# A change to a kernel

A Trainium2 kernel in raw Bass. Each change is traced through the code before it is run; then its result is given, and at the end why.

## The inputs

From the reference program:

~~~python
kernel_name = 'mk_prb_d2_jaxref_r8_45b87c'
~~~

The reference program's inputs, by name, type and shape:

~~~text
L0_attn_x: float32 [16, 512, 128]
L0_attn_Wq: float32 [128, 128]
L0_attn_Wk: float32 [128, 128]
L0_attn_Wv: float32 [128, 128]
L0_attn_Wo: float32 [128, 128]
L0_attn_rel: float32 [16, 129]
L0_attn_ln_gamma: float32 [128]
L0_attn_ln_beta: float32 [128]
L0_ffn_norm1_w: float32 [128]
L0_ffn_norm2_w: float32 [128]
L0_ffn_Wq: float32 [128, 128]
L0_ffn_Wdkv: float32 [64, 128]
L0_ffn_Wuk: float32 [128, 64]
L0_ffn_Wuv: float32 [128, 64]
L0_ffn_Wo: float32 [128, 128]
L0_ffn_ln_g: float32 [64]
L0_ffn_ln_b: float32 [64]
L0_ffn_gate_w: float32 [4, 128]
L0_ffn_gate_b: float32 [4]
L0_ffn_W1: float32 [4, 512, 128]
L0_ffn_b1: float32 [4, 512]
L0_ffn_W2: float32 [4, 128, 512]
L0_ffn_b2: float32 [4, 128]
L1_attn_W1: float32 [256, 128]
L1_attn_b1: float32 [256]
L1_attn_W2: float32 [128, 256]
L1_attn_b2: float32 [128]
L1_attn_Wq: float32 [128, 128]
L1_attn_Wk: float32 [128, 128]
L1_attn_Wv: float32 [128, 128]
L1_attn_Wo: float32 [128, 128]
L1_ffn_gate_w: float32 [32, 128]
L1_ffn_gate_bias: float32 [32]
L1_ffn_w_gate: float32 [32, 64, 128]
L1_ffn_w_up: float32 [32, 64, 128]
L1_ffn_w_down: float32 [32, 128, 64]
L1_ffn_sh_gate: float32 [128, 128]
L1_ffn_sh_up: float32 [128, 128]
L1_ffn_sh_down: float32 [128, 128]
~~~

## The kernel

This version passes the check below. Parts that the changes do not touch are left out, as marked.

~~~python
import concourse.bass as bass
from concourse import mybir
from contextlib import ExitStack
import numpy as np
F32 = mybir.dt.float32
BF16 = mybir.dt.bfloat16
ALU = mybir.AluOpType
ACT = mybir.ActivationFunctionType
AX = mybir.AxisListType
T, D, H, DH = 512, 128, 16, 8
TT = T // 128
HID0, E0 = 2048, 4
E1, TOPK, GROUPS, TOPG = 32, 8, 8, 4
HT = HID0 // 128
MASKED = -1e30
CONSTANTS = [-0.5, 0.5, 1e-5, 1e-6, 1.0, -1.0, 1.0 / D]
RSQ8 = float(1.0 / np.sqrt(8.0))
UNITS = [(0, 0), (1, 0), (1, 1), (0, 1), (2, 0), (2, 1)]
CAUSAL_STEPS = [[(0, 0)], [(1, 0), (3, 384)], [(2, 0)]]
FULL_STEPS = [[(k, 0)] for k in range(4)]
def steps_of(a):
    return FULL_STEPS if a == 2 else CAUSAL_STEPS
def first_query(a, kt):
    return 0 if a == 2 else 128 * kt
def step_width(a, s):
    return sum(T - first_query(a, kt) for kt, _ in steps_of(a)[s])
def max_items(u):
    return [("mx", u, hl, qt) for hl in range(8) for qt in range(TT)]
def exp_items(u):
    s_n = len(steps_of(UNITS[u][0]))
    out = []
    for n in range(2 * s_n):
        out += [("st", u, n // s_n, pair, n % s_n) for pair in range(2)]
        if n >= 2 and (n - 1) % s_n == 0:
            out.append(("fin", u, (n - 2) // s_n))
        if n >= 1:
            out.append(("pv", u, (n - 1) // s_n, (n - 1) % s_n))
    return out + [("pv", u, 1, s_n - 1), ("fin", u, 1)]
def merged(exps, maxes, lead=0, tail=0):
    end = len(exps) - tail
    out, m = list(exps[:lead]), 0
    for n, item in enumerate(exps[lead:end]):
        out.append(item)
        upto = (n + 1) * len(maxes) // (end - lead)
        out += maxes[m:upto]
        m = upto
    return out, list(exps[end:])
def beside(u, maxes, lead, tail):
    out, rest = merged(exp_items(u), maxes, lead, tail)
    return out + [("mrow", (u + 1) % 6)] + rest
def experts0(lo, hi):
    chunks = [[("moe0", lo)]] + [[("moe0", n), ("down0", n - 1)] for n in range(lo + 1, hi)]
    return chunks + [[("down0", hi - 1)]]
def with_experts(exps, first, last):
    before, beside_pv, behind = experts0(0, first), experts0(first, last), experts0(last, HT // 2)
    out = sum(before[:-1], []) + exps[:2] + before[-1]
    for item in exps[2:]:
        out.append(item)
        if item[0] == "pv" and beside_pv:
            out += beside_pv.pop(0)
    return out + sum(behind, [])
def experts1(n, maxes):
    return [("moe1", n)] + maxes[:2] + [("down1", n - 1 if n else HT)] + maxes[2:] + [("comb", n)]
def later(items, *moves):
    out = list(items)
    for item, by in moves:
        n = out.index(item)
        out.insert(n + by, out.pop(n))
    return out
def spread(items, others, first, every):
    out, rest = [], list(others)
    for n, item in enumerate(items):
        out.append(item)
        if n >= first and (n - first) % every == 0 and rest:
            out.append(rest.pop(0))
    return out + rest
TAIL = 8
MX0, MX3, MX4 = max_items(0), max_items(3), max_items(4)
NORM = [("ln", 0), ("xn", 0)]
PROJECT = [("zT", 0), ("qk0", 0), ("v0", 0), ("latln", 0), ("q1", 0), ("latn", 0), ("q1hi", 0), ("latT", 0),
           ("k1", 0), ("k1hi", 0)]
CHOICE = (MX3[16:18] + [("woT", 1)] + MX3[18:20] + [("wo", 1)] + MX3[20:26] + [("z2T", 0)] + MX3[26:28]
          + [("gate0", 0)] + MX3[28:31] + [("ohT", 0)] + MX3[31:] + [("mrow", 3)])
EARLY1, MX4_A_TILE = 5, 3
EXPERTS1 = [("moe1", HT), ("combT", 0)]
for n in range(HT):
    EXPERTS1 += [NORM[0]] if n == HT - 5 else []
    EXPERTS1 += [NORM[1]] if n == HT - 2 else []
    EXPERTS1 += experts1(n, MX4[max(0, MX4_A_TILE * (n - EARLY1)):max(0, MX4_A_TILE * (n - EARLY1 + 1))])
EXPERTS1 += [("mrow", 4), ("down1", HT - 1), ("y1", 0)]
OPENING = NORM + PROJECT + MX0 + [("mrow", 0)]
LAYER0 = (spread(beside(0, max_items(1), 8, TAIL), [("v1", 0)], 1, 1) + beside(1, max_items(2), 5, TAIL)
          + sum(merged(exp_items(2), MX3[:16], 5), []) + CHOICE + with_experts(exp_items(3), 3, 6))
LAYER0 += [("wo", 0), ("y0", 0)]
LAYER0 = later(LAYER0, (("mrow", 1), 2), (("fin", 0, 1), 2), (("mrow", 2), 2), (("fin", 1, 1), 2), (("mrow", 3), 1),
               (("fin", 3, 1), 1))
LAYER0.insert(LAYER0.index(("fin", 1, 0)), ("x", 0))
LAYER0.insert(LAYER0.index(("down0", HT // 2 - 2)), ("woT", 0))
LAYER1 = (EXPERTS1 + spread(beside(4, max_items(5), 0, TAIL), PROJECT, 0, 5)
          + beside(5, MX0, 8, TAIL) + [("woT", 2), ("wo", 2)])
LAYER1 = later(LAYER1, (("mrow", 5), 2), (("fin", 4, 1), 2), (("mrow", 0), 2))
PROJECTED = ["hT", "hid", "met", "vT", "qk2", "v2"]
SMALLS = ["fin", "mrow", "woT", "wo", "z2T", "gate0", "ohT", "y0", "combT", "y1", "latT"]
def of(kinds, items):
    return [i for i in items if i[0] in kinds]
BLOCKS = ((0, 1, 2, 0, 1, 0), (0, 1, 2, 1, 2, 2))
PART_ROWS = 8 * len(BLOCKS[0])
STORED = 16 * 2 * len(BLOCKS[0])
LOADED = 16 * 4
class Uses:
    def __init__(self, ring, maxima, small, pv, tiles, **others):
        self.ring, self.maxima, self.small, self.pv, self.tiles = (
            {k: n for n, k in enumerate(x)} for x in (ring, maxima, small, pv, tiles))
        self.pv_order = pv
        self.raised = dict(
            ring_full=len(ring), ring_free0=2 * ((len(ring) + 1) // 2), ring_free1=2 * (len(ring) // 2),
            max_full=len(maxima), max_free0=(len(maxima) + 1) // 2, max_free1=len(maxima) // 2,
            small_full=len(small), small_free=len(small), pv_free=len(pv), probs_used=len(tiles), **others)
RINGS = ["zT", "qk0", "v0", "q1", "k1", "v1", "st", "moe0", "moe1"]
BEFORE = Uses(
    of(RINGS, OPENING), of(["mx"], OPENING), of(SMALLS, OPENING), [], [],
    x_in=16, out_done=0, stats=2, rstd=2, xn=1, za=1, zb=1, lat=1, hi=4, parts=4, scr_w=2 * STORED,
    stk0=LOADED, stk1=0, nmax0=64, nmax1=0, nmax_parts=1, roped=2, acc=0, ssq=0, z2=0, onehot=0, squares=0,
    vrow=0, logm=0, lns=0, metric=0, x0=0, comb=0, comb_hi=0, combS=0, silu=0, dve=3, pool=14)
TURN = Uses(
# ... lines 126 to 130 left out
    x_in=16, out_done=16, stats=3, rstd=4, xn=2, za=1, zb=1, lat=1, hi=6, parts=6, scr_w=3 * STORED,
# ... lines 132 to 139 left out
PRIMED = ("ring_full", "ring_free0", "ring_free1", "max_free0", "max_free1", "small_free", "pv_free",
          "probs_used")
def layers_kernel(nc, batches, x, out, w0, w1, w1k, w2, m0_up, m0_down, m0_b2, m0_gate, m1_gate_w,
# ... lines 143 to 145 left out
    scr = nc.dram_tensor("scratch_parts", (3, 2, H, PART_ROWS + 2, T), BF16, kind="Internal").ap()
    ctx = ExitStack()
    with ctx:
        def sb(name, shape, dt=F32):
            return ctx.enter_context(nc.sbuf_tensor(name, shape, dt))
        W0 = sb("W0", [128, 4, 128])
        W1 = sb("W1", [128, 448])
        W1k = sb("W1k", [64, 3, 128])
        W2 = sb("W2", [128, 8, 128])
        up0 = sb("up0", [128, HT, 128])
        down0 = sb("down0", [128, HT, 128])
        b2row = sb("b2row", [128, 128])
        gate0 = sb("gate0", [128, E0])
        gw1 = sb("gw1", [128, HT, 128])
        uw1 = sb("uw1", [128, HT, 128])
        dw1 = sb("dw1", [128, HT, 128])
        shared = sb("shared", [128, 3, 128])
        router = sb("router", [128, E1])
        col = sb("col", [128, cols.shape[1]])
        rowc = sb("rowc", [128, rows.shape[1]])
        cosT = sb("cosT", [128, T])
        sinT = sb("sinT", [128, T])
        ident = sb("ident", [128, 128])
        identb = sb("identb", [128, 128], BF16)
        causT = sb("causT", [128, 128], BF16)
        causS = sb("causS", [128, 128], BF16)
        sel0 = sb("sel0", [128, E0, 128], BF16)
        sel1 = sb("sel1", [128, HT, 128], BF16)
        biasT = sb("biasT", [128, 3, H, 256], BF16)
        biasS = sb("biasS", [128, 2, H, 256], BF16)
        qst = sb("qst", [128, 2, 8, T], BF16)
        kst = sb("kst", [128, 2, 4, T], BF16)
        q3 = sb("q3", [128, 3, T], BF16)
# ... lines 179 to 181 left out
        probs = sb("probs", [128, 4, 2, T])
        wk = [sb(f"wk{n}", [128, T]) for n in range(6)]
        h1 = sb("h1", [128, 2, T])
        xt, xn, acc = sb("xt", [128, TT, 128]), sb("xn", [128, TT, 128]), sb("acc", [128, TT, 128])
        za, zb = sb("za", [128, TT, 128]), sb("zb", [128, TT, 128])
        otok, oT, oq = sb("otok", [128, TT, 128]), sb("oT", [128, T]), sb("oq", [128, T])
        x2 = sb("x2", [128, TT, 128])
# ... lines 189 to 197 left out
        const = sb("const", [128, len(CONSTANTS), TT])
# ... lines 199 to 209 left out
        PS = ctx.enter_context(nc.psum_tensor("PS", [128, 8, T], F32))
        PVB, SMB = 4, 7
        SM = PS[:, SMB, :]
        SM_rows = SM.rearrange("p (t c) -> p t c", t=TT)
        PVT = PS[:, PVB, :]
        ACC0 = PS[:, 5 + TURN.maxima["acc0"] % 2, :]
        z2T, hT, vT, hmT, latT = zaT, zaT, zbT, t1, rk
        sem = {n: ctx.enter_context(nc.semaphore(n)) for n in per}
        loads = ctx.enter_context(nc.semaphore("loads"))
        built = ctx.enter_context(nc.semaphore("built"))
        rel_in = ctx.enter_context(nc.semaphore("rel_in"))
        bias = ctx.enter_context(nc.semaphore("bias"))
        block = ctx.enter_context(nc.Block())
        gamma, beta, norm1, norm2, ln_g, ln_b, b2m, eta, mu0 = (col[:, n:n + 1] for n in range(9))
        b1m = [col[:, 9 + n:10 + n] for n in range(2)]
        rel_far = [col[:, 11 + n:12 + n] for n in range(H)]
        b1e = [col[:, 27 + n:28 + n] for n in range(HT)]
        gate_b, tie_w = rowc[:, 0:E0], rowc[:, E0:2 * E0]
        gate_bias = rowc[:, 8:8 + E1]
        earlier = rowc[:, 40:40 + GROUPS * GROUPS].rearrange("p (a b) -> p a b", a=GROUPS)
        LOADS = [(W0, w0), (W1, w1), (W1k, w1k), (W2, w2), (up0, m0_up), (down0, m0_down),
                 (gate0, m0_gate), (gw1, m1_gate_w), (uw1, m1_up_w), (dw1, m1_down_w), (shared, m1_shared),
                 (router, m1_router), (col, cols), (rowc, rows), (cosT, rope_cos), (sinT, rope_sin),
                 (ident, eye), (identb, eye_b), (causT, causal_t), (causS, causal_s), (sel0, pick0),
                 (sel1, pick1)]
        N_LOADS = 16 * (len(LOADS) + 8)
        def token_outputs(a):
            return zb if a == 0 else otok
        def rows_of(t, n):
            return t[:, n * 128:(n + 1) * 128]
        def at(it, name, n):
            n += name in PRIMED
            return n if it is None else it * per[name] + (before[name] + n)
        def stack_ready(it, now, u):
            name = f"stk{u % 2}"
            return sem[name], at(it, name, now.nth_stack[u] * LOADED)
        def nmax_ready(it, n, slot):
            name = f"nmax{slot}"
            return sem[name], at(it, name, 64 * n)
        def silu_place(n):
            return 0 if n == HT else n + 1
        def unfused(engine):
            n = 0 if engine is nc.vector else 1
            engine.tensor_tensor(spare[:, n:n + 1], const[:, 0, 0:1], const[:, 0, 0:1], ALU.mult)
        def stack_freed(now, u):
            if u == 1 or now is BEFORE:
                return 0
            had = 4 if u == 0 else u - 2
            return now.ring[("st", had, 1, 1, len(steps_of(UNITS[had][0])) - 1)] + 1
        @block.sync
        def _(sp):
            for t, d in LOADS:
                sp.dma_start(t[:], d).then_inc(loads, 16)
            sp.wait_ge(built, 4)
            sp.dma_start(b2row[0:E0, :], m0_b2).then_inc(loads, 16)
            for s in range(2):
                for g in range(2):
                    sp.dma_start(kst[64 * g + 48:64 * g + 50, s], ones2).then_inc(loads, 16)
            for a in range(3):
                sp.dma_start(scr[a, 0, :, PART_ROWS:], zeros2).then_inc(loads, 16)
            tab = probs[:].rearrange("p a b t -> p (a b t)")
            sp.dma_start(tab, rel_t).then_inc(rel_in, 16)
            sp.dma_start(h1[:, 0, 0:256], mask_t).then_inc(rel_in, 16)
            sp.dma_start(h1[:, 1, 0:256], mask_s).then_inc(rel_in, 16)
            sp.wait_ge(bias, H + 5)
            sp.dma_start(tab, rel_s).then_inc(rel_in, 16)
            now, it = BEFORE, None
            def store_parts(a):
                def blocks(n, parts):
                    for block, part in enumerate(BLOCKS[n]):
                        if part in parts:
                            sp.dma_start(scr[a, n, :, 8 * block:8 * block + 8], (q3, k3)[n][:, part, :])\
                                .then_inc(sem["scr_w"], 16)
                q, k = (0, (0,), (1, 2)), (1, (2,), (0, 1))
                if a == 2:
                    first_parts, other_parts, seen = ((k, 1), (q, 2)), ((k, 1), (q, 2)), 0
                else:
                    first_parts, other_parts, seen = ((q, 1), (k, 2)), ((q, 1), (k, 2)), 2 * a
                hi, parts = (0, 0) if a == 2 else (now.first["hi"] + seen, now.first["parts"] + seen)
                for (n, first, _), count in first_parts:
                    sp.wait_ge(sem["hi"], at(it, "hi", hi + count))
                    blocks(n, first)
                for (n, _, others), count in other_parts:
                    sp.wait_ge(sem["parts"], at(it, "parts", parts + count))
                    blocks(n, others)
            def load_stack(u):
                a, hf = UNITS[u]
                s = u % 2
                name = sem[f"stk{s}"]
                if now is BEFORE or u == 4:
                    sp.wait_ge(sem["scr_w"], at(it, "scr_w", STORED))
                elif u != 5:
                    sp.wait_ge(sem["ring_full"], at(it, "ring_full", stack_freed(now, u)))
                for n, (t, rows_n) in enumerate(((qst, PART_ROWS + 2), (kst, PART_ROWS))):
                    src = scr[a, n, 8 * hf:8 * hf + 8, 0:rows_n].rearrange("(p g) r t -> g r p t", g=2)
                    for g in range(2):
                        dst = t[:, s, g::2] if n == 0 else t[:, s]
                        sp.dma_start(dst[64 * g:64 * g + rows_n], src[g]).then_inc(name, 16)
            def load_nmax(u, stored=None):
                s = u % 2
                sp.wait_ge(sem["small_free"], at(it, "small_free", now.small[("mrow", u)] + 1))
                for g in range(2):
                    for part in range(2):
                        sp.dma_start(qst[64 * g + 48 + part:64 * g + 49 + part, s, g::2],
                                     nmrow[8 * part + g:8 * part + 8:2, :]).then_inc(sem[f"nmax{s}"], 16)
                    if stored is not None and g == 0:
                        sp.wait_ge(sem["scr_w"], at(it, "scr_w", stored))
            store_parts(0)
            load_stack(0)
            store_parts(1)
            load_nmax(0, stored=2 * STORED)
            with sp.Fori(0, batches) as it:
                now = TURN
                load_stack(1)
# ... lines 324 to 336 left out
                load_nmax(0, stored=3 * STORED)
            sp.wait_ge(sem["nmax0"], before["nmax0"] + batches * per["nmax0"])
            sp.wait_ge(sem["scr_w"], before["scr_w"] + batches * per["scr_w"])
        @block.tensor
        def _(pe):
            pe.wait_ge(loads, N_LOADS)
            pe.wait_ge(bias, 2 * H + 8)
            pe.wait_ge(built, 6)
            now, it = BEFORE, None
            def claim_ring(key):
                n = now.ring[key]
                pe.wait_ge(sem[f"ring_free{n % 2}"], at(it, f"ring_free{n % 2}", 2 * (n // 2)))
                return 2 * (n % 2)
            def claim_max(key):
                n = now.maxima[key]
                pe.wait_ge(sem[f"max_free{n % 2}"], at(it, f"max_free{n % 2}", n // 2))
                return 5 + n % 2
            def claim_small(key):
                pe.wait_ge(sem["small_free"], at(it, "small_free", now.small[key]))
            def drained(*keys):
                for slot in range(2):
                    last = max((now.ring[key] for key in keys if now.ring[key] % 2 == slot), default=None)
                    if last is not None:
                        pe.wait_ge(sem[f"ring_free{slot}"], at(it, f"ring_free{slot}", 2 * (last // 2) + 2))
            def transposes(dst, src, n=TT, width=128):
                for t in range(n):
                    mm = nc.tensor.transpose(dst[0:width, t * 128:(t + 1) * 128], src[:, t, :], ident[:])
                return mm
            def by_rows(dst, lhs, rhs, width=128, k=128):
                for t in range(TT):
                    mm = nc.tensor.matmul(dst[:, t * width:(t + 1) * width], rows_of(lhs, t)[0:k], rhs,
                                          start=True, stop=True)
                return mm
            def row_max(u, hl, qt):
# ... lines 371 to 375 left out
                                      kst[:, s, hl // 2, 0:keys], start=True, stop=(a == 2))
                if a == 0:
                    w = min(256, keys)
                    for part in range(2):
                        mm = nc.tensor.matmul(PS[:, b, keys - w:keys], identb[:], biasS[:, part, h, 256 - w:256],
                                              start=False, stop=(part == 1))
                elif a == 1:
                    mm = nc.tensor.matmul(PS[:, b, keys - 128:keys], identb[:], causS[:], start=False, stop=True)
                mm.then_inc(sem["max_full"], 1)
# ... lines 385 to 420 left out
            def attend(items):
                for item in items:
# ... lines 423 to 542 left out
                    elif kind == "moe1":
# ... lines 544 to 546 left out
                        nc.tensor.matmul(PS[:, b, :], gw, hT, start=True, stop=True)
                        nc.tensor.matmul(PS[:, b + 1, :], uw, hT, start=True, stop=True).then_inc(sem["ring_full"], 1)
                    elif kind == "comb":
                        if item[1] == 0:
                            pe.wait_ge(sem["combS"], at(it, "combS", 1))
                        b = claim_max(item)
                        nc.tensor.matmul(PS[:, b, :], sel1[:, item[1], :], combS[:], start=True, stop=True)\
                            .then_inc(sem["max_full"], 1)
                    elif kind == "down1":
                        n = item[1]
                        if n == HT:
                            drained(("moe1", n))
                            pe.wait_ge(sem["pv_free"], at(it, "pv_free", now.pv["acc1"]))
                        else:
                            c = now.maxima[("comb", n)]
                            pe.wait_ge(sem[f"max_free{c % 2}"], at(it, f"max_free{c % 2}", c // 2 + 1))
                        lhs = shared[:, 2, :] if n == HT else dw1[:, n, :]
                        nc.tensor.matmul(PVT, lhs, probs[:, now.tiles[("moe1", n)] % 4, 0, :], start=(n == HT),
                                         stop=(n == HT - 1))\
                            .then_inc(sem["probs_used"], 1)
            attend(OPENING)
            with pe.Fori(0, batches) as it:
                now = TURN
                attend(LAYER0)
                b = claim_ring("hT")
                pe.wait_ge(sem["xn"], at(it, "xn", 1))
                transposes(PS[:, b, :], xn).then_inc(sem["ring_full"], 1)
                drained("hT")
                claim_small("gate1")
                by_rows(SM, hT, router[:], width=E1).then_inc(sem["small_full"], 1)
                b = claim_ring("hid")
                for i in range(2):
# ... lines 579 to 585 left out
                b = claim_ring("vT")
                pe.wait_ge(sem["vrow"], at(it, "vrow", 1))
                transposes(PS[:, b, :], zb).then_inc(sem["ring_full"], 1)
                drained("vT")
# ... lines 590 to 593 left out
                b = claim_ring("v2")
                by_rows(PS[:, b, :], vT, W2[:, 2, :]).then_inc(sem["ring_full"], 1)
                attend(LAYER1)
        @block.scalar
        def _(act):
            act.wait_ge(loads, N_LOADS)
            act.wait_ge(built, 6)
            tab = probs[:].rearrange("p a b t -> p (a b t)").rearrange("p (h c) -> p h c", h=H)
            act.wait_ge(bias, H)
            act.activation(biasT[:, 0], tab, ACT.Copy).then_inc(bias, 1)
            act.wait_ge(bias, 2 * H + 5)
            act.activation(biasS[:, 0], tab, ACT.Copy).then_inc(bias, 1)
            act.dma_start(xt[:], x[0].rearrange("(t p) c -> p t c", p=128)).then_inc(sem["x_in"], 16)
            now, it = BEFORE, None
            def full(key):
                act.wait_ge(sem["ring_full"], at(it, "ring_full", now.ring[key] + 1))
                return 2 * (now.ring[key] % 2), sem[f"ring_free{now.ring[key] % 2}"]
            def small(key):
                act.wait_ge(sem["small_full"], at(it, "small_full", now.small[key] + 1))
            def by_token(dst, src, scale):
                for t in range(TT):
                    last = act.activation(dst[:, t, :], src[:, t, :], ACT.Copy, scale=scale[:, t:t + 1])
                return last
            def v_columns(v):
                return v[:].rearrange("p t h c -> p (t h) c")[:, :, 0:DH]
            def v_source(b):
                return PS[:, b, :].rearrange("p (n d) -> p n d", d=DH)
            def attend(items):
                for item in items:
                    kind, u = item[0], item[1]
# ... lines 624 to 627 left out
                    elif kind == "zT":
                        b, free = full(item)
                        act.activation(zaT, PS[:, b, :], ACT.Identity, scale=gamma, bias=beta).then_inc(free, 1)
                        act.activation(zbT, PS[:, b + 1, :], ACT.Copy, scale=norm1).then_inc(free, 1)
                    elif kind == "qk0":
# ... lines 633 to 644 left out
                        act.wait_ge(sem["parts"], at(it, "parts", now.first["parts"] + 2))
# ... lines 646 to 656 left out
                        act.dma_start(xt[:], x[it + 1].rearrange("(t p) c -> p t c", p=128)).then_inc(sem["x_in"], 16)
# ... lines 658 to 707 left out
                    elif kind == "y0":
                        act.wait_ge(sem["probs_used"], at(it, "probs_used", now.tiles[("moe0", HT // 2 - 1)] + 1))
                        act.activation(t2, ACC0, ACT.Copy).then_inc(sem["max_free%d" % (now.maxima["acc0"] % 2)], 1)
                    elif kind == "combT":
                        small(item)
                        act.activation(combS[0:E1], SM[0:E1], ACT.Copy).then_inc(sem["comb_hi"], 1)
                    elif kind == "moe1":
                        p = silu_place(item[1])
# ... lines 716 to 725 left out
                    elif kind == "y1":
                        act.wait_ge(sem["probs_used"], at(it, "probs_used", now.tiles[("moe1", HT - 1)] + 1))
                        act.activation(t2, PVT, ACT.Copy).then_inc(sem["pv_free"], 1)
            attend(OPENING)
            with act.Fori(0, batches) as it:
                now = TURN
                attend(LAYER0)
                b, free = full("hT")
                act.activation(hT, PS[:, b, :], ACT.Copy).then_inc(free, 1)
                act.activation(hmT, PS[:, b, :], ACT.Identity, bias=mu0).then_inc(free, 1)
                small("gate1")
                act.activation(lg[:, 0].rearrange("p t e -> p (t e)"), SM[:, 0:TT * E1], ACT.Exp, scale=-1.0)\
                    .then_inc(sem["small_free"], 1)
                b, free = full("hid")
                for i in range(2):
                    act.activation(h1[:, i, :], PS[:, b + i, :], ACT.Tanh, bias=b1m[i]).then_inc(free, 1)
                b, free = full("met")
                act.activation(t1, PS[:, b, :], ACT.Tanh, bias=b2m).then_inc(free, 2)
                act.wait_ge(sem["logm"], at(it, "logm", 1))
                act.activation(st[:, 10, :], st[:, 9, :], ACT.Ln).then_inc(sem["lns"], 1)
                b, free = full("vT")
                act.activation(vT, PS[:, b, :], ACT.Copy).then_inc(free, 2)
                b, _ = full("qk2")
                act.wait_ge(sem["scr_w"], at(it, "scr_w", 0))
                act.activation(k3[:, 2, :], PS[:, b + 1, :], ACT.Copy).then_inc(sem["hi"], 1)
                act.wait_ge(sem["metric"], at(it, "metric", 1))
                act.activation(q3[:, 0, :], qf, ACT.Copy).then_inc(sem["hi"], 1)
                b, free = full("v2")
                act.activation(v_columns(vb), v_source(b), ACT.Copy).then_inc(free, 2)
                attend(LAYER1)
            act.wait_ge(sem["x_in"], batches * 16 + 16)
        @block.vector
        def _(dve):
            count = [0]
            tab = probs[:].rearrange("p a b t -> p (a b t)").rearrange("p (h c) -> p h c", h=H)
            dve.wait_ge(loads, N_LOADS)
            for n, (parts, mask) in enumerate(((biasT, h1[:, 0, 0:256]), (biasS, h1[:, 1, 0:256]))):
                dve.wait_ge(rel_in, 48 + 16 * n)
                base = n * (H + 5)
                for h in range(H):
                    dve.scalar_tensor_tensor(tab[:, h, :], tab[:, h, :], rel_far[h], mask,
                                             ALU.subtract, ALU.add).then_inc(bias, 1)
                dve.wait_ge(bias, base + H + 1)
                dve.tensor_tensor(tab, tab, parts[:, 0], ALU.subtract).then_inc(bias, 1)
                dve.wait_ge(bias, base + H + 2)
                if n == 0:
                    dve.tensor_copy(parts[:, 1], tab).then_inc(bias, 1)
                    dve.wait_ge(bias, base + H + 3)
                    dve.tensor_tensor(parts[:, 2], tab, parts[:, 1], ALU.subtract).then_inc(bias, 2)
                    dve.wait_ge(bias, base + H + 5)
                else:
                    dve.tensor_copy(parts[:, 1], tab).then_inc(bias, 1)
                    dve.wait_ge(bias, base + H + 3)
            now, it = BEFORE, None
            def step(instruction):
                count[0] += 1
                instruction.then_inc(sem["dve"], 1)
                dve.wait_ge(sem["dve"], at(it, "dve", count[0]))
            def full(key):
                dve.wait_ge(sem["ring_full"], at(it, "ring_full", now.ring[key] + 1))
                return 2 * (now.ring[key] % 2), sem[f"ring_free{now.ring[key] % 2}"]
            def small(key):
                dve.wait_ge(sem["small_full"], at(it, "small_full", now.small[key] + 1))
            def statistics(src, width=128):
                for t in range(TT):
                    last = dve.bn_stats(bst[:, t, :], src[:, t, 0:width])
                step(last)
                unfused(nc.vector)
                for t in range(TT):
                    last = dve.bn_aggr(mv[:, t, :], bst[:, t, :])
                last.then_inc(sem["stats"], 1)
            def normalise(dst, src, rstd):
                for t in range(TT):
                    last = dve.tensor_scalar(dst[:, t, :], src[:, t, :], mv[:, t, 0:1], rstd[:, t:t + 1],
                                             ALU.subtract, ALU.mult)
                return last
            def attend(items):
                for item in items:
                    kind, u = item[0], item[1]
                    if kind == "ln":
                        dve.wait_ge(sem["x_in"], at(it, "x_in", 16))
# ... lines 807 to 891 left out
                    elif kind == "combT":
# ... lines 893 to 896 left out
                        step(dve.tensor_copy(penT[0:E1], rq[0:E1]))
                        dve.tensor_tensor(combS[64:96], rq[0:E1], penT[0:E1], ALU.subtract).then_inc(sem["combS"], 1)
                    elif kind == "comb" or item == ("moe1", HT):
                        n = item[1]
# ... lines 901 to 904 left out
                        if n == HT:
                            dve.wait_ge(sem["probs_used"], at(it, "probs_used", m - 3))
                            dve.tensor_tensor(probs[:, m % 4, 0, :], s, PS[:, b + 1, :], ALU.mult).then_inc(free, 2)
                            continue
                        dve.tensor_tensor(s, s, PS[:, b + 1, :], ALU.mult).then_inc(free, 2)
# ... lines 910 to 915 left out
                    elif kind == "y1":
                        small(item)
                        dve.tensor_tensor(acc[:], acc[:], SM_rows, ALU.add).then_inc(sem["small_free"], 1)
            attend(OPENING)
            counted_before["dve"], count[0] = count[0], 0
            with dve.Fori(0, batches) as it:
                now = TURN
# ... lines 923 to 987 left out
                dve.wait_ge(sem["hi"], at(it, "hi", 1))
                dve.tensor_tensor(rk, PS[:, b + 1, :], k3[:, 2, :], ALU.subtract).then_inc(free, 2)
                attend(LAYER1)
                dve.wait_ge(sem["x0"], at(it, "x0", 1))
# ... lines 992 to 995 left out
        @block.gpsimd
        def _(pool):
            count = [0]
            pool.memset(qst[:], 0.0).then_inc(built, 1)
            pool.memset(kst[:], 0.0).then_inc(built, 1)
            pool.memset(b2row[:], 0.0).then_inc(built, 1)
            for n, c in enumerate(CONSTANTS):
                last = pool.memset(const[:, n, :], c)
            last.then_inc(built, 1)
            for t in (va, vb):
                pool.memset(t[:], 0.0)
            pool.memset(ohT[:], 0.0)
            pool.memset(penT[:], 0.0)
            pool.memset(combS[:], 0.0)
            pool.memset(st[:], 0.0).then_inc(built, 1)
            pool.wait_ge(built, 5)
            for t in (va, vb):
                last = pool.memset(t[:].rearrange("p t h c -> p (t h) c")[:, :, DH:DH + 1], 1.0)
            last.then_inc(built, 1)
            pool.wait_ge(built, 6)
            for name in PRIMED:
                pool.sem_inc(sem[name], 1)
            now, it = BEFORE, None
            def step(instruction):
                count[0] += 1
                instruction.then_inc(sem["pool"], 1)
                pool.wait_ge(sem["pool"], at(it, "pool", count[0]))
            def with_constant(dst, src, op, c):
                return pool.tensor_tensor(dst, src, const[:, CONSTANTS.index(c), :], op)
            def add(dst, src, c):
                return with_constant(dst, src, ALU.add, c)
            def at_least(dst, src, c):
                unfused(nc.gpsimd)
                return pool.tensor_scalar(dst, src, c, None, ALU.max)
            def power(dst, src, c):
                return with_constant(dst, src, ALU.pow, c)
            def sum_power(dst, src, c, exponent):
                step(add(dst, src, c))
                return power(dst, dst, exponent)
            def parts(dst, mid, lo, rest):
                unfused(nc.gpsimd)
                step(pool.tensor_copy(dst[:, mid, :], rest))
                pool.tensor_tensor(dst[:, lo, :], rest, dst[:, mid, :], ALU.subtract)\
                    .then_inc(sem["parts"], 1)
            S = [st[:, n, :] for n in range(16)]
# ... lines 1041 to 1111 left out
def _host(x):
# ... lines 1113 to 1122 left out
    w2 = t(i["L1_attn_W2"])
    w1 = t(i["L1_attn_W1"])
# ... lines 1125 to 1132 left out
    cols = [i["L0_attn_ln_gamma"], i["L0_attn_ln_beta"], i["L0_ffn_norm1_w"], i["L0_ffn_norm2_w"],
            pad(i["L0_ffn_ln_g"]), pad(i["L0_ffn_ln_b"]), i["L1_attn_b2"], eta, mu,
            i["L1_attn_b1"][:128], i["L1_attn_b1"][128:]]
# ... lines 1136 to 1138 left out
    rows = np.concatenate([i["L0_ffn_gate_b"], np.arange(E0, 0, -1).astype(f), i["L1_ffn_gate_bias"], tri])
# ... lines 1140 to 1143 left out
    pick0 = np.zeros((128, E0, 128), f)
    for e in range(E0):
        pick0[e, e] = 1
    pick1 = np.zeros((128, HT, 128), f)
    for n in range(HT):
        for part in range(3):
# ... lines 1150 to 1152 left out
    return dict(
        x=con(np.concatenate([i["L0_attn_x"], np.zeros((1, T, D), f)])),
        w0=stack(*(t(i["L0_attn_" + n]) for n in ("Wq", "Wk", "Wv", "Wo"))),
        w1=con(np.concatenate([mq, mq[:, swap], t(i["L0_ffn_Wdkv"]), t(i["L0_ffn_Wo"])], 1)),
        w1k=stack(uk, uk[:, swap], t(i["L0_ffn_Wuv"])),
        w2=stack(*(t(i["L1_attn_" + n]) for n in ("Wq", "Wk", "Wv", "Wo")), w1[:, :128], w1[:, 128:],
                 w2[:128], w2[128:]),
        m0_up=con(t(i["L0_ffn_W1"].reshape(HID0, D)).reshape(D, HT, 128)),
        m0_down=tiles(i["L0_ffn_W2"].transpose(0, 2, 1).reshape(HID0, D)),
        m0_b2=con(i["L0_ffn_b2"]), m0_gate=con(t(i["L0_ffn_gate_w"])),
        m1_gate_w=con(t(i["L1_ffn_w_gate"].reshape(HID0, D)).reshape(D, HT, 128)),
        m1_up_w=con(t(i["L1_ffn_w_up"].reshape(HID0, D)).reshape(D, HT, 128)),
        m1_down_w=tiles(i["L1_ffn_w_down"].transpose(0, 2, 1).reshape(HID0, D)),
        m1_shared=stack(*(t(i["L1_ffn_" + n]) for n in ("sh_gate", "sh_up", "sh_down"))),
        m1_router=con(t(i["L1_ffn_gate_w"])),
        cols=con(np.stack(cols, 1)), rows=con(np.broadcast_to(rows, (128, rows.shape[0]))),
        rel_t=con(rel[:, np.clip(c - p, 0, far)].transpose(1, 0, 2).reshape(128, -1)),
        rel_s=con(rel[:, np.clip(128 + p - c, 0, far)].transpose(1, 0, 2).reshape(128, -1)),
        mask_t=np.where(c < p, MASKED, 0).astype(f), mask_s=np.where(c > 128 + p, MASKED, 0).astype(f),
        causal_t=np.where(sq[None] < sq[:, None], MASKED, 0).astype(bf),
        causal_s=np.where(sq[None] > sq[:, None], MASKED, 0).astype(bf),
        rope_cos=con(np.tile(np.concatenate([cos, cos]), (H, 1))),
        rope_sin=con(np.tile(np.concatenate([-sin, sin]), (H, 1))),
        eye=np.eye(128, dtype=f), eye_b=np.eye(128).astype(bf), pick0=pick0.astype(bf), pick1=pick1.astype(bf),
        ones2=np.ones((2, 4, T), bf), zeros2=np.zeros((H, 2, T), bf),
    )
def kernel(**inputs):
    from concourse import bacc as _bacc
    from concourse.bass_utils import run_bass_kernel_spmd as _run
    nc = _bacc.Bacc("TRN2", target_bir_lowering=False, num_devices=1)
    arrays = _host(inputs)
    b = arrays["x"].shape[0] - 1
    args = {n: nc.dram_tensor(f"in_{n}", a.shape, mybir.dt.from_np(a.dtype), kind="ExternalInput").ap()
            for n, a in arrays.items()}
    out = nc.dram_tensor("out_0", (b, T, D), F32, kind="ExternalOutput").ap()
    layers_kernel(nc, b, out=out, before=BEFORE.raised, per=TURN.raised, **args)
    r = _run(nc, [{f"in_{n}": a for n, a in arrays.items()}], core_ids=[0])
    return r.results[0]["out_0"]
~~~

## The check

Each version is built for the chip and then run in the instruction-level simulator with its race detector on. The run must end, and the outputs must be finite and agree with the reference within bounds. A version can fail by a data race, a semaphore race, a deadlock, NaN or inf, wrong values, a read of memory that it has not written, or a refusal by the build. The simulator fills memory that was never written with NaN and refuses most reads of bytes that still belong to an earlier tile.

## Change 1, to the kernel above

~~~diff
--- before.py
+++ after.py
@@ -45,8 +45,8 @@
         out += maxes[m:upto]
         m = upto
     return out, list(exps[end:])
-def beside(u, maxes, lead, tail):
-    out, rest = merged(exp_items(u), maxes, lead, tail)
+def beside(u, maxes):
+    out, rest = merged(exp_items(u), maxes, LEADS[u], TAILS[u])
     return out + [("mrow", (u + 1) % 6)] + rest
 def experts0(lo, hi):
     chunks = [[("moe0", lo)]] + [[("moe0", n), ("down0", n - 1)] for n in range(lo + 1, hi)]
@@ -74,30 +74,32 @@
         if n >= first and (n - first) % every == 0 and rest:
             out.append(rest.pop(0))
     return out + rest
-TAIL = 8
+LEADS = {0: 4, 1: 4, 2: 4, 4: 0, 5: 4}
+TAILS = {0: 8, 1: 8, 4: 8, 5: 7}
 MX0, MX3, MX4 = max_items(0), max_items(3), max_items(4)
 NORM = [("ln", 0), ("xn", 0)]
 PROJECT = [("zT", 0), ("qk0", 0), ("v0", 0), ("latln", 0), ("q1", 0), ("latn", 0), ("q1hi", 0), ("latT", 0),
            ("k1", 0), ("k1hi", 0)]
 CHOICE = (MX3[16:18] + [("woT", 1)] + MX3[18:20] + [("wo", 1)] + MX3[20:26] + [("z2T", 0)] + MX3[26:28]
           + [("gate0", 0)] + MX3[28:31] + [("ohT", 0)] + MX3[31:] + [("mrow", 3)])
-EARLY1, MX4_A_TILE = 5, 3
+EARLY1, MX4_A_TILE = 4, 3
 EXPERTS1 = [("moe1", HT), ("combT", 0)]
 for n in range(HT):
     EXPERTS1 += [NORM[0]] if n == HT - 5 else []
     EXPERTS1 += [NORM[1]] if n == HT - 2 else []
     EXPERTS1 += experts1(n, MX4[max(0, MX4_A_TILE * (n - EARLY1)):max(0, MX4_A_TILE * (n - EARLY1 + 1))])
 EXPERTS1 += [("mrow", 4), ("down1", HT - 1), ("y1", 0)]
-OPENING = NORM + PROJECT + MX0 + [("mrow", 0)]
-LAYER0 = (spread(beside(0, max_items(1), 8, TAIL), [("v1", 0)], 1, 1) + beside(1, max_items(2), 5, TAIL)
-          + sum(merged(exp_items(2), MX3[:16], 5), []) + CHOICE + with_experts(exp_items(3), 3, 6))
+FIRST_STAGE, FIRST_MAXIMA = NORM + PROJECT, MX0 + [("mrow", 0)]
+OPENING = FIRST_STAGE + FIRST_MAXIMA
+LAYER0 = (spread(beside(0, max_items(1)), [("v1", 0)], 1, 1) + beside(1, max_items(2))
+          + sum(merged(exp_items(2), MX3[:16], LEADS[2]), []) + CHOICE + with_experts(exp_items(3), 3, 6))
 LAYER0 += [("wo", 0), ("y0", 0)]
 LAYER0 = later(LAYER0, (("mrow", 1), 2), (("fin", 0, 1), 2), (("mrow", 2), 2), (("fin", 1, 1), 2), (("mrow", 3), 1),
                (("fin", 3, 1), 1))
 LAYER0.insert(LAYER0.index(("fin", 1, 0)), ("x", 0))
 LAYER0.insert(LAYER0.index(("down0", HT // 2 - 2)), ("woT", 0))
-LAYER1 = (EXPERTS1 + spread(beside(4, max_items(5), 0, TAIL), PROJECT, 0, 5)
-          + beside(5, MX0, 8, TAIL) + [("woT", 2), ("wo", 2)])
+LAYER1 = (EXPERTS1 + spread(beside(4, max_items(5)), PROJECT, 0, 3)
+          + beside(5, MX0) + [("woT", 2), ("wo", 2)])
 LAYER1 = later(LAYER1, (("mrow", 5), 2), (("fin", 4, 1), 2), (("mrow", 0), 2))
 PROJECTED = ["hT", "hid", "met", "vT", "qk2", "v2"]
 SMALLS = ["fin", "mrow", "woT", "wo", "z2T", "gate0", "ohT", "y0", "combT", "y1", "latT"]
@@ -172,7 +174,7 @@
         sel0 = sb("sel0", [128, E0, 128], BF16)
         sel1 = sb("sel1", [128, HT, 128], BF16)
         biasT = sb("biasT", [128, 3, H, 256], BF16)
-        biasS = sb("biasS", [128, 2, H, 256], BF16)
+        biasS = sb("biasS", [128, H, 256], BF16)
         qst = sb("qst", [128, 2, 8, T], BF16)
         kst = sb("kst", [128, 2, 4, T], BF16)
         q3 = sb("q3", [128, 3, T], BF16)
@@ -219,6 +221,7 @@
         built = ctx.enter_context(nc.semaphore("built"))
         rel_in = ctx.enter_context(nc.semaphore("rel_in"))
         bias = ctx.enter_context(nc.semaphore("bias"))
+        first_loads = ctx.enter_context(nc.semaphore("first_loads"))
         block = ctx.enter_context(nc.Block())
         gamma, beta, norm1, norm2, ln_g, ln_b, b2m, eta, mu0 = (col[:, n:n + 1] for n in range(9))
         b1m = [col[:, 9 + n:10 + n] for n in range(2)]
@@ -227,12 +230,18 @@
         gate_b, tie_w = rowc[:, 0:E0], rowc[:, E0:2 * E0]
         gate_bias = rowc[:, 8:8 + E1]
         earlier = rowc[:, 40:40 + GROUPS * GROUPS].rearrange("p (a b) -> p a b", a=GROUPS)
-        LOADS = [(W0, w0), (W1, w1), (W1k, w1k), (W2, w2), (up0, m0_up), (down0, m0_down),
-                 (gate0, m0_gate), (gw1, m1_gate_w), (uw1, m1_up_w), (dw1, m1_down_w), (shared, m1_shared),
-                 (router, m1_router), (col, cols), (rowc, rows), (cosT, rope_cos), (sinT, rope_sin),
-                 (ident, eye), (identb, eye_b), (causT, causal_t), (causS, causal_s), (sel0, pick0),
-                 (sel1, pick1)]
-        N_LOADS = 16 * (len(LOADS) + 8)
+        FIRST = [(col, cols), (rowc, rows), (ident, eye), (W0, w0), (W1, w1), (W1k, w1k), (cosT, rope_cos),
+                 (sinT, rope_sin), (identb, eye_b)]
+        LOADS = [(causT, causal_t), (causS, causal_s), (up0, m0_up), (down0, m0_down), (gate0, m0_gate),
+                 (sel0, pick0), (W2, w2), (gw1, m1_gate_w), (uw1, m1_up_w), (dw1, m1_down_w),
+                 (shared, m1_shared), (router, m1_router), (sel1, pick1)]
+        N_FIRST = 16 * (len(FIRST) + 3)
+        N_LOADS = 16 * (len(LOADS) + 5)
+        tab = probs[:].rearrange("p a b t -> p (a b t)")
+        tab_heads = tab.rearrange("p (h c) -> p h c", h=H)
+        masks = x2[:].rearrange("p t c -> p (t c)").rearrange("p (n c) -> p n c", n=2)
+        BIAS_S = H + 1
+        BIAS_T = BIAS_S + H + 4
         def token_outputs(a):
             return zb if a == 0 else otok
         def rows_of(t, n):
@@ -258,6 +267,13 @@
             return now.ring[("st", had, 1, 1, len(steps_of(UNITS[had][0])) - 1)] + 1
         @block.sync
         def _(sp):
+            for t, d in FIRST:
+                sp.dma_start(t[:], d).then_inc(first_loads, 16)
+            for a in range(3):
+                sp.dma_start(scr[a, 0, :, PART_ROWS:], zeros2).then_inc(first_loads, 16)
+            for n, mask in enumerate((mask_t, mask_s)):
+                sp.dma_start(masks[:, n, :], mask).then_inc(rel_in, 16)
+            sp.dma_start(tab, rel_s).then_inc(rel_in, 16)
             for t, d in LOADS:
                 sp.dma_start(t[:], d).then_inc(loads, 16)
             sp.wait_ge(built, 4)
@@ -265,14 +281,7 @@
             for s in range(2):
                 for g in range(2):
                     sp.dma_start(kst[64 * g + 48:64 * g + 50, s], ones2).then_inc(loads, 16)
-            for a in range(3):
-                sp.dma_start(scr[a, 0, :, PART_ROWS:], zeros2).then_inc(loads, 16)
-            tab = probs[:].rearrange("p a b t -> p (a b t)")
-            sp.dma_start(tab, rel_t).then_inc(rel_in, 16)
-            sp.dma_start(h1[:, 0, 0:256], mask_t).then_inc(rel_in, 16)
-            sp.dma_start(h1[:, 1, 0:256], mask_s).then_inc(rel_in, 16)
-            sp.wait_ge(bias, H + 5)
-            sp.dma_start(tab, rel_s).then_inc(rel_in, 16)
+            sp.wait_ge(first_loads, N_FIRST)
             now, it = BEFORE, None
             def store_parts(a):
                 def blocks(n, parts):
@@ -317,6 +326,8 @@
             store_parts(0)
             load_stack(0)
             store_parts(1)
+            sp.wait_ge(bias, BIAS_S)
+            sp.dma_start(tab, rel_t).then_inc(rel_in, 16)
             load_nmax(0, stored=2 * STORED)
             with sp.Fori(0, batches) as it:
                 now = TURN
@@ -339,8 +350,7 @@
             sp.wait_ge(sem["scr_w"], before["scr_w"] + batches * per["scr_w"])
         @block.tensor
         def _(pe):
-            pe.wait_ge(loads, N_LOADS)
-            pe.wait_ge(bias, 2 * H + 8)
+            pe.wait_ge(first_loads, N_FIRST)
             pe.wait_ge(built, 6)
             now, it = BEFORE, None
             def claim_ring(key):
@@ -376,9 +386,8 @@
                                       kst[:, s, hl // 2, 0:keys], start=True, stop=(a == 2))
                 if a == 0:
                     w = min(256, keys)
-                    for part in range(2):
-                        mm = nc.tensor.matmul(PS[:, b, keys - w:keys], identb[:], biasS[:, part, h, 256 - w:256],
-                                              start=False, stop=(part == 1))
+                    mm = nc.tensor.matmul(PS[:, b, keys - w:keys], identb[:], biasS[:, h, 256 - w:256],
+                                          start=False, stop=True)
                 elif a == 1:
                     mm = nc.tensor.matmul(PS[:, b, keys - 128:keys], identb[:], causS[:], start=False, stop=True)
                 mm.then_inc(sem["max_full"], 1)
@@ -564,7 +573,11 @@
                         nc.tensor.matmul(PVT, lhs, probs[:, now.tiles[("moe1", n)] % 4, 0, :], start=(n == HT),
                                          stop=(n == HT - 1))\
                             .then_inc(sem["probs_used"], 1)
-            attend(OPENING)
+            attend(FIRST_STAGE)
+            pe.wait_ge(bias, BIAS_S)
+            pe.wait_ge(loads, N_LOADS)
+            attend(FIRST_MAXIMA)
+            pe.wait_ge(bias, BIAS_T)
             with pe.Fori(0, batches) as it:
                 now = TURN
                 attend(LAYER0)
@@ -596,14 +609,9 @@
                 attend(LAYER1)
         @block.scalar
         def _(act):
-            act.wait_ge(loads, N_LOADS)
+            act.dma_start(xt[:], x[0].rearrange("(t p) c -> p t c", p=128)).then_inc(sem["x_in"], 16)
+            act.wait_ge(first_loads, N_FIRST)
             act.wait_ge(built, 6)
-            tab = probs[:].rearrange("p a b t -> p (a b t)").rearrange("p (h c) -> p h c", h=H)
-            act.wait_ge(bias, H)
-            act.activation(biasT[:, 0], tab, ACT.Copy).then_inc(bias, 1)
-            act.wait_ge(bias, 2 * H + 5)
-            act.activation(biasS[:, 0], tab, ACT.Copy).then_inc(bias, 1)
-            act.dma_start(xt[:], x[0].rearrange("(t p) c -> p t c", p=128)).then_inc(sem["x_in"], 16)
             now, it = BEFORE, None
             def full(key):
                 act.wait_ge(sem["ring_full"], at(it, "ring_full", now.ring[key] + 1))
@@ -726,7 +734,12 @@
                     elif kind == "y1":
                         act.wait_ge(sem["probs_used"], at(it, "probs_used", now.tiles[("moe1", HT - 1)] + 1))
                         act.activation(t2, PVT, ACT.Copy).then_inc(sem["pv_free"], 1)
-            attend(OPENING)
+            attend(FIRST_STAGE)
+            act.wait_ge(bias, H)
+            act.activation(biasS[:], tab_heads, ACT.Copy).then_inc(bias, 1)
+            attend(FIRST_MAXIMA)
+            act.wait_ge(bias, BIAS_S + H)
+            act.activation(biasT[:, 0], tab_heads, ACT.Copy).then_inc(bias, 1)
             with act.Fori(0, batches) as it:
                 now = TURN
                 attend(LAYER0)
@@ -757,25 +770,8 @@
         @block.vector
         def _(dve):
             count = [0]
-            tab = probs[:].rearrange("p a b t -> p (a b t)").rearrange("p (h c) -> p h c", h=H)
-            dve.wait_ge(loads, N_LOADS)
-            for n, (parts, mask) in enumerate(((biasT, h1[:, 0, 0:256]), (biasS, h1[:, 1, 0:256]))):
-                dve.wait_ge(rel_in, 48 + 16 * n)
-                base = n * (H + 5)
-                for h in range(H):
-                    dve.scalar_tensor_tensor(tab[:, h, :], tab[:, h, :], rel_far[h], mask,
-                                             ALU.subtract, ALU.add).then_inc(bias, 1)
-                dve.wait_ge(bias, base + H + 1)
-                dve.tensor_tensor(tab, tab, parts[:, 0], ALU.subtract).then_inc(bias, 1)
-                dve.wait_ge(bias, base + H + 2)
-                if n == 0:
-                    dve.tensor_copy(parts[:, 1], tab).then_inc(bias, 1)
-                    dve.wait_ge(bias, base + H + 3)
-                    dve.tensor_tensor(parts[:, 2], tab, parts[:, 1], ALU.subtract).then_inc(bias, 2)
-                    dve.wait_ge(bias, base + H + 5)
-                else:
-                    dve.tensor_copy(parts[:, 1], tab).then_inc(bias, 1)
-                    dve.wait_ge(bias, base + H + 3)
+            dve.wait_ge(first_loads, N_FIRST)
+            dve.wait_ge(built, 1)
             now, it = BEFORE, None
             def step(instruction):
                 count[0] += 1
@@ -916,7 +912,23 @@
                     elif kind == "y1":
                         small(item)
                         dve.tensor_tensor(acc[:], acc[:], SM_rows, ALU.add).then_inc(sem["small_free"], 1)
-            attend(OPENING)
+            def above_far(mask):
+                for h in range(H):
+                    dve.scalar_tensor_tensor(tab_heads[:, h, :], tab_heads[:, h, :], rel_far[h], masks[:, mask, :],
+                                             ALU.subtract, ALU.add).then_inc(bias, 1)
+            attend(FIRST_STAGE)
+            dve.wait_ge(rel_in, 48)
+            above_far(1)
+            attend(FIRST_MAXIMA)
+            dve.wait_ge(rel_in, 64)
+            above_far(0)
+            dve.wait_ge(bias, BIAS_S + H + 1)
+            dve.tensor_tensor(tab_heads, tab_heads, biasT[:, 0], ALU.subtract).then_inc(bias, 1)
+            dve.wait_ge(bias, BIAS_S + H + 2)
+            dve.tensor_copy(biasT[:, 1], tab_heads).then_inc(bias, 1)
+            dve.wait_ge(bias, BIAS_S + H + 3)
+            dve.tensor_tensor(biasT[:, 2], tab_heads, biasT[:, 1], ALU.subtract).then_inc(bias, 1)
+            dve.wait_ge(bias, BIAS_T)
             counted_before["dve"], count[0] = count[0], 0
             with dve.Fori(0, batches) as it:
                 now = TURN
@@ -996,12 +1008,12 @@
         @block.gpsimd
         def _(pool):
             count = [0]
+            for n, c in enumerate(CONSTANTS):
+                last = pool.memset(const[:, n, :], c)
+            last.then_inc(built, 1)
             pool.memset(qst[:], 0.0).then_inc(built, 1)
             pool.memset(kst[:], 0.0).then_inc(built, 1)
             pool.memset(b2row[:], 0.0).then_inc(built, 1)
-            for n, c in enumerate(CONSTANTS):
-                last = pool.memset(const[:, n, :], c)
-            last.then_inc(built, 1)
             for t in (va, vb):
                 pool.memset(t[:], 0.0)
             pool.memset(ohT[:], 0.0)
~~~

### Trace

1. Hunks in order.
- `beside` takes lead and tail from `LEADS`/`TAILS`: lead 8→4 (unit 0), 5→4 (units 1, 2), 8→4 (unit 5); tail 8→7 (unit 5).
- `EARLY1` goes 5→4, `OPENING` is split into `FIRST_STAGE` and `FIRST_MAXIMA`, and PROJECT is spread every 3 instead of every 5.
- `biasS` loses its second part, giving [128, H, 256].
- New semaphore `first_loads`; `FIRST`, `LOADS`, `N_FIRST`, `N_LOADS`; shared views `tab`, `tab_heads`, `masks` (on x2, formerly h1); `BIAS_S`, `BIAS_T`.
- SP: the DMAs are reordered, and rel_s comes before rel_t.
- PE: waits split; `row_max` does one bias matmul.
- ACT: x load first, bias copies moved behind the two stages.
- DVE: bias building moved, start waits reduced.
- Pool: the `const` memsets move to the front.

2. Load counts. `FIRST` has 9 entries, plus 3 zeros2 stores: 12 DMAs, 192 = `16 * (len(FIRST) + 3)`. `LOADS` has 13, plus b2row and four ones2: 18 DMAs, 288 = `16 * (len(LOADS) + 5)`. 9 + 13 = 22, the old table's length, so nothing was dropped. Both are waited for at their full sum, which the Trainium skill gives as the point where all data has landed.

3. `rel_in`: mask_t, mask_s and rel_s give 48, matching `dve.wait_ge(rel_in, 48)`. The fourth DMA is issued only after `sp.wait_ge(bias, BIAS_S)`, so it cannot help meet 48. It brings 64, the second wait.

4. `bias` by hand, H = 16. `above_far(1)` gives 16. ACT waits for 16, copies biasS, 17 = `BIAS_S`. `above_far(0)` gives 33. ACT waits `BIAS_S + H` = 33, copies biasT[:, 0], 34. DVE waits 34, subtracts, 35; waits 35, copies, 36; waits 36, subtracts, 37. `BIAS_T` = 17 + 16 + 4 = 37. Could a DVE increment of `above_far(0)` meet a wait for 17 in place of ACT's? It needs rel_in 64, hence rel_t, hence SP past 17. No.

5. Memory of `tab` (probs). rel_t overwrites it after 17, which is ACT's completed read of `tab` for biasS, itself behind all 16 DVE writes. The rows are rewritten only after 64. ACT reads at 33 and DVE subtracts in place at 34. Can ACT's first exponentials write probs while DVE still reads for biasT[:, 2]? PE waits `BIAS_T` before `attend(LAYER0)`, so no LAYER0 score reaches the ring before 37. Score tiles in biasT are behind the same wait; `row_max` reads biasS behind `pe.wait_ge(bias, BIAS_S)`.

6. Cycle at start? DVE finishes FIRST_STAGE with help from PE, ACT and Pool, none of which waits for bias inside it. ACT then waits 16 from DVE; PE waits 17 and `loads`, whose last DMAs need only built 4. SP performs `store_parts(0)`, `load_stack(0)` and `store_parts(1)` before waiting for 17, so any scr_w wait of the first stage is served. `load_nmax(0)` comes after 17, which does not need it. The rel_t issue does not wait for maxima. No cycle in the printed lines.

7. DVE's weaker start. Formerly it waited for `loads`, and through the bias copies for ACT's built 6. Now: `dve.wait_ge(built, 1)`. Pool's first increment is now on the last const memset, so `unfused`'s const[:, 0, 0:1] is written. The built sequence is const 1, qst 2, kst 3, b2row 4, st 5, va/vb 6. SP's built 4 still covers kst and b2row. The DVE could now run before the memsets of st, va, vb, penT. Printed DVE work before any PE result is `statistics` (bst, mv) and `normalise`; anything after a ring_full follows PE's `pe.wait_ge(built, 6)`. Whether mv or bst are separate tensors stands in lines left out, and that is not guessed.

8. Early operands. FIRST_STAGE on PE uses transposes (ident) and projections of layers 0 and 1 (W0, W1, W1k), with cosT/sinT for the rotation and col for scalars; all are in `FIRST`. W2, causS, sel0, sel1, up0 and b2row are PE operands and sit behind `pe.wait_ge(loads, N_LOADS)`. identb for `row_max` is in `FIRST`. kst's ones rows are in `loads`, before the maxima. The zeros2 rows of scr are read by `load_stack`; SP waits `N_FIRST` first.

9. `masks` over x2: 4·128 = 512 = 2·256 columns, fp32, both starting at partition 0 as tab does, so no quadrant difference. Would something write x2 before `above_far(0)`? The name is absent from the printed FIRST_STAGE lines, and ("x", 0) is a LAYER0 item at fin(1, 0), behind PE's `BIAS_T`. Apart from the mask loads, the writers of x2 are in left-out lines, a residual risk.

10. Values. biasS keeps one bf16 part, so a row maximum's bias is off by bf16 rounding, roughly one part in 256 or less. The maximum only shifts the exponent; the shift enters numerator and the ones-column denominator of va alike and cancels. Scores still use biasT's three parts. The mask -1e30 survives bf16. In `row_max` the main matmul has `stop=(a == 2)` and the bias one `start=False, stop=True`: same bank, accumulation kept.

11. MX4 schedule. n = 4 takes [0:3], n = 9 takes [15:18], n = 14 takes [30:33] → 2 items, n = 15 takes [33:36] → none. All 32 occur before ("mrow", 4). `down1` waits for its own `comb` key, so the interleaving only changes numbers.

12. Unit 4: exp_items is 16 st + 8 pv + 2 fin = 26. Tail 8 leaves 18 + 32 = 50 items before mrow 5. PROJECT's ten items went in after base indices 0, 5, …, 45 and now 0, 3, …, 27: all before mrow 5 in both versions. The relative order q1hi → mrow 5, on which an SP blocked on either would depend, is unchanged. SP's loop body is left out. Could q1 reuse t2 while y1's transposes read it? PE issues y1 first and completes matmuls in program order, so q1's ring_full comes later.

13. Leads. mx(2) starts after four exps of unit 1, so all st of unit 0 (slot 0) are already listed; `stack_freed` is met. mx(0) beside unit 5 comes after unit 4's last st, likewise. mx(1) beside unit 0 needs stk1, and `load_stack(1)` opens SP's loop. `later` moves fins and mrows by 2, less than every following lead of 4. Tail 7 leaves one st of step 6 before mrow 0; fin(5, 1) still ends the unit. Item counts do not change, so per-turn raises keep their parity; positions come from `Uses` keys.

14. ACT's x load precedes all waits; xt has no earlier writer and x_in still starts at 16. SBUF shrinks by 8 KiB per partition, and one semaphore is added.

15. Weighing. No printed line shows a fault. The riskiest new access is the rel_t load into probs while the maxima run, and its rework after them. It is closed by `sp.wait_ge(bias, BIAS_S)` and by `pe.wait_ge(bias, BIAS_T)`. What remains is hidden use of x2 and DVE's early start, a possible race rather than a shown one. The forecast is a pass.

Verdict before the run: it passes the check (chance of passing: 80 in 100).

### Result

The version passed the check.

## Why change 1 passed

A near version read memory that it had not written, or went out of bounds:

~~~text
RuntimeError: Attempt to read data for sbuf tensor const (id: 61) accessed memory that's uninitialized
~~~

From that version to this one:

~~~diff
--- before.py
+++ after.py
@@ -772,4 +772,5 @@
             count = [0]
             dve.wait_ge(first_loads, N_FIRST)
+            dve.wait_ge(built, 1)
             now, it = BEFORE, None
             def step(instruction):
@@ -1008,10 +1009,10 @@
         def _(pool):
             count = [0]
+            for n, c in enumerate(CONSTANTS):
+                last = pool.memset(const[:, n, :], c)
+            last.then_inc(built, 1)
             pool.memset(qst[:], 0.0).then_inc(built, 1)
             pool.memset(kst[:], 0.0).then_inc(built, 1)
             pool.memset(b2row[:], 0.0).then_inc(built, 1)
-            for n, c in enumerate(CONSTANTS):
-                last = pool.memset(const[:, n, :], c)
-            last.then_inc(built, 1)
             for t in (va, vb):
                 pool.memset(t[:], 0.0)
~~~

The easiest place to break is the DVE's early start. `statistics` calls `unfused(nc.vector)`, which reads `const[:, 0, 0:1]`; its first call is presumably in the first `ln`, whose body is left out after the `x_in` wait, before the DVE needs any PE result. The old kernel covered this through `dve.wait_ge(loads, N_LOADS)`: the b2row and `ones2` loads in that total stood behind `sp.wait_ge(built, 4)`, and the fourth `built` increment came from the last `const` memset. The change replaces that wait with `first_loads`, which no Pool work feeds.

`dve.wait_ge(built, 1)`, together with the `const` memsets moved in front of `qst`, restores the order. Only the last of the seven `const` memsets increments, and each Q7 core runs its share in order, so value 1 means all of them are written.

The near version lacks both edits and stops with "sbuf tensor const ... uninitialized". The message names the tensor, not the reader; the early `unfused` read is the likely one. The wait without the move would have been met by the `qst` memset (not run).

The rule, that bytes must be written before they are read, comes from the check and the message. The table rework is ordered by `sp.wait_ge(bias, BIAS_S)` and `pe.wait_ge(bias, BIAS_T)`.

On a chip. No chip run of this version is shown, and a pass in the simulator leaves that open.

The trace in hindsight. The forecast was right. Step 7 decided it: it found the `const` read and the first `built` increment, though step 15 ranked the `rel_t` rework as riskier.
False in step 8: "projections of layers 0 and 1"; `w1` and `w1k` come from `L0_ffn_` arrays, so both belong to layer 0.
False in step 13: "mx(2) starts after four exps", it is five, since `merged` appends an item first; "moves fins and mrows by 2", but ("mrow", 3) and ("fin", 3, 1) move by 1, and the other mrows move within a tail; "one st of step 6", it is n = 6, step 2 of the second half, and after `later` both of its st items precede mrow 0.
Steps 9 and 12 rested partly on left-out lines; in the simulator the result settles the x2 and early-start doubts.

To carry over. When an engine's start-up wait is narrowed, list every constant it reads before its first cross-engine result, and check that the remaining count is raised by that constant's own memset, by a later one on the same engine, or by work that stood behind a wait for one of these (as the old `loads` total did), rather than only by an earlier memset.
